# Start-up of the Perceiver kernel: constant loads, PE warm-up, PSUM banks of the first query projection, and the cross-engine order up to the first attention group

A Trainium2 kernel in raw Bass, reviewed for correctness before it was run.

## The reference

~~~python
import numpy as np
import jax
import jax.numpy as jnp
def _softmax(x, axis=-1):
    return jax.nn.softmax(x, axis=axis)
def _gelu(x):
    return jax.nn.gelu(x, approximate=True)
def _silu(x):
    return jax.nn.silu(x)
def _sigmoid(x):
    return jax.nn.sigmoid(x)
def _layernorm(x, axis=-1, eps=1e-05):
    m = jnp.mean(x, axis=axis, keepdims=True)
    v = jnp.var(x, axis=axis, keepdims=True)
    return (x - m) / jnp.sqrt(v + eps)
def _scatter_add(tgt, idx, src, axis=0):
    return tgt.at[idx].add(src)
def _segment_sum(src, seg, n):
    return jax.ops.segment_sum(src, seg, n)
kernel_name = 'mk_perceiver_d1_seqx_r4_ec94cd'
def setup_inputs(seed: int=0):
    np.random.seed(seed)
    _w = jnp.asarray
    def _rec_inputs():
        import jax
        import jax.numpy as jnp
        _rk = jax.random.key(seed)
        x = -0.0002928 + 1 * jax.random.normal(jax.random.fold_in(_rk, 1), (4, 64, 256), jnp.float32)
        _lenS = 64 - jax.random.randint(jax.random.fold_in(_rk, 7), (4,), 0, max(1, 64 // 4) + 1, jnp.int32)
        _lenS2 = 1024 - jax.random.randint(jax.random.fold_in(_rk, 8), (4,), 0, max(1, 1024 // 4) + 1, jnp.int32)
        _ctx_1024P = jax.random.normal(jax.random.fold_in(_rk, 11), (4, 16, 256), jnp.float32)
        _ctx_1024c = jax.random.dirichlet(jax.random.fold_in(_rk, 511), 0.3 * jnp.ones((16,), jnp.float32), (4, 1024))
        _ctx_1024t = jnp.einsum('bsk,bkd->bsd', _ctx_1024c, _ctx_1024P)
        _ctx_1024t = _ctx_1024t * jax.lax.rsqrt(jnp.mean(jnp.square(_ctx_1024t)) + 1e-12) * 0.953939
        ctx_1024 = -1.39393e-06 + 0.999914 * (_ctx_1024t + 0.3 * jax.random.normal(jax.random.fold_in(_rk, 611), (4, 1024, 256), jnp.float32))
        return (x, ctx_1024)
    x, ctx_1024 = _rec_inputs()
    def _L0_xattn_setup():
        import jax, jax.numpy as jnp
        import numpy as np
        HEADS = 16
        DIM_HEAD = 64
        QUERY_DIM = 256
        CTX_DIM = 256
        INNER = HEADS * DIM_HEAD
        key = jax.random.key(seed)
        ks = jax.random.split(key, 7)
        B, N, M = (2, 512, 512)
        s = 0.02
        return {'x': jax.random.normal(ks[0], (B, N, QUERY_DIM), dtype=jnp.float32), 'context': jax.random.normal(ks[1], (B, M, CTX_DIM), dtype=jnp.float32), 'Wq': jax.random.normal(ks[2], (QUERY_DIM, INNER), dtype=jnp.float32) * s, 'Wk': jax.random.normal(ks[3], (CTX_DIM, INNER), dtype=jnp.float32) * s, 'Wv': jax.random.normal(ks[4], (CTX_DIM, INNER), dtype=jnp.float32) * s, 'Wo': jax.random.normal(ks[5], (INNER, QUERY_DIM), dtype=jnp.float32) * s, 'bo': jnp.zeros((QUERY_DIM,), dtype=jnp.float32)}
    _L0_xattn_all = _L0_xattn_setup()
    _L0_xattn_in = {k: v for k, v in _L0_xattn_all.items() if k in ('Wq', 'Wk', 'Wv', 'Wo', 'bo')}
    del _L0_xattn_all
    def _L0_attn_setup():
        import jax, jax.numpy as jnp
        import numpy as np
        B, S, D, H = (2, 512, 256, 16)
        HD = D // H
        EPS = 1e-05
        key = jax.random.key(seed)
        kx, kq, kk, kv, kb = jax.random.split(key, 5)
        sc = 0.02
        return {'x': jax.random.normal(kx, (B, S, D), dtype=jnp.float32), 'Wq': jax.random.normal(kq, (D, D), dtype=jnp.float32) * sc, 'Wk': jax.random.normal(kk, (D, D), dtype=jnp.float32) * sc, 'Wv': jax.random.normal(kv, (D, D), dtype=jnp.float32) * sc, 'rel_bias_table': jax.random.normal(kb, (2 * S - 1, H), dtype=jnp.float32) * sc, 'ln_gamma': jnp.ones((D,), dtype=jnp.float32), 'ln_beta': jnp.zeros((D,), dtype=jnp.float32)}
    _L0_attn_all = _L0_attn_setup()
    _L0_attn_in = {k: v for k, v in _L0_attn_all.items() if k in ('Wq', 'Wk', 'Wv', 'rel_bias_table', 'ln_gamma', 'ln_beta')}
    del _L0_attn_all
    def _L0_ffn_setup():
        import jax, jax.numpy as jnp
        import numpy as np
        B, T, D, H, E, K = (2, 256, 256, 16, 8, 2)
        HS = D // H
        FF = 4 * D
        def layernorm(x, g, b, eps=1e-05):
            m = jnp.mean(x, axis=-1, keepdims=True)
            v = jnp.mean((x - m) ** 2, axis=-1, keepdims=True)
            return (x - m) * jax.lax.rsqrt(v + eps) * g + b
        key = jax.random.key(seed)
        ks = jax.random.split(key, 10)
        s = 0.02
        return {'x': jax.random.normal(ks[0], (B, T, D), jnp.float32), 'Wq': jax.random.normal(ks[1], (H, D, HS), jnp.float32) * s, 'Wk': jax.random.normal(ks[2], (H, D, HS), jnp.float32) * s, 'Wv': jax.random.normal(ks[3], (H, D, HS), jnp.float32) * s, 'gate_W': jax.random.normal(ks[4], (D, E), jnp.float32) * s, 'W1': jax.random.normal(ks[5], (E, D, FF), jnp.float32) * s, 'b1': jnp.zeros((E, FF), jnp.float32), 'W2': jax.random.normal(ks[6], (E, FF, D), jnp.float32) * s, 'b2': jnp.zeros((E, D), jnp.float32), 'ln1_g': jnp.ones((D,), jnp.float32), 'ln1_b': jnp.zeros((D,), jnp.float32), 'ln2_g': jnp.ones((D,), jnp.float32), 'ln2_b': jnp.zeros((D,), jnp.float32)}
    _L0_ffn_all = _L0_ffn_setup()
    _L0_ffn_in = {k: v for k, v in _L0_ffn_all.items() if k in ('Wq', 'Wk', 'Wv', 'gate_W', 'W1', 'b1', 'W2', 'b2', 'ln1_g', 'ln1_b', 'ln2_g', 'ln2_b')}
    del _L0_ffn_all
    return {'x': x, 'ctx_1024': ctx_1024, 'L0_xattn_Wq': _L0_xattn_in['Wq'], 'L0_xattn_Wk': _L0_xattn_in['Wk'], 'L0_xattn_Wv': _L0_xattn_in['Wv'], 'L0_xattn_Wo': _L0_xattn_in['Wo'], 'L0_xattn_bo': _L0_xattn_in['bo'], 'L0_attn_Wq': _L0_attn_in['Wq'], 'L0_attn_Wk': _L0_attn_in['Wk'], 'L0_attn_Wv': _L0_attn_in['Wv'], 'L0_attn_rel_bias_table': _L0_attn_in['rel_bias_table'], 'L0_attn_ln_gamma': _L0_attn_in['ln_gamma'], 'L0_attn_ln_beta': _L0_attn_in['ln_beta'], 'L0_ffn_Wq': _L0_ffn_in['Wq'], 'L0_ffn_Wk': _L0_ffn_in['Wk'], 'L0_ffn_Wv': _L0_ffn_in['Wv'], 'L0_ffn_gate_W': _L0_ffn_in['gate_W'], 'L0_ffn_W1': _L0_ffn_in['W1'], 'L0_ffn_b1': _L0_ffn_in['b1'], 'L0_ffn_W2': _L0_ffn_in['W2'], 'L0_ffn_b2': _L0_ffn_in['b2'], 'L0_ffn_ln1_g': _L0_ffn_in['ln1_g'], 'L0_ffn_ln1_b': _L0_ffn_in['ln1_b'], 'L0_ffn_ln2_g': _L0_ffn_in['ln2_g'], 'L0_ffn_ln2_b': _L0_ffn_in['ln2_b']}
def reference(x, ctx_1024, L0_xattn_Wq, L0_xattn_Wk, L0_xattn_Wv, L0_xattn_Wo, L0_xattn_bo, L0_attn_Wq, L0_attn_Wk, L0_attn_Wv, L0_attn_rel_bias_table, L0_attn_ln_gamma, L0_attn_ln_beta, L0_ffn_Wq, L0_ffn_Wk, L0_ffn_Wv, L0_ffn_gate_W, L0_ffn_W1, L0_ffn_b1, L0_ffn_W2, L0_ffn_b2, L0_ffn_ln1_g, L0_ffn_ln1_b, L0_ffn_ln2_g, L0_ffn_ln2_b):
    import jax
    import jax.numpy as jnp
    def _L0_xattn_ref(x, context, Wq, Wk, Wv, Wo, bo):
        import jax, jax.numpy as jnp
        import numpy as np
        HEADS = 16
        DIM_HEAD = 64
        QUERY_DIM = 256
        CTX_DIM = 256
        INNER = HEADS * DIM_HEAD
        B, N, _ = x.shape
        M = context.shape[1]
        scale = DIM_HEAD ** (-0.5)
        q = (x @ Wq).reshape(B, N, HEADS, DIM_HEAD).transpose(0, 2, 1, 3)
        k = (context @ Wk).reshape(B, M, HEADS, DIM_HEAD).transpose(0, 2, 1, 3)
        v = (context @ Wv).reshape(B, M, HEADS, DIM_HEAD).transpose(0, 2, 1, 3)
        sim = jnp.einsum('bhid,bhjd->bhij', q, k) * scale
        attn = jax.nn.softmax(sim, axis=-1)
        out = jnp.einsum('bhij,bhjd->bhid', attn, v)
        out = out.transpose(0, 2, 1, 3).reshape(B, N, INNER)
        return out @ Wo + bo
    def _L0_attn_ref(x, Wq, Wk, Wv, rel_bias_table, ln_gamma, ln_beta):
        import jax, jax.numpy as jnp
        import numpy as np
        B, S, D, H = (2, 512, 256, 16)
        HD = D // H
        EPS = 1e-05
        bs, seq_len, d_model = x.shape
        scale = d_model ** (-0.5)
        q = jnp.einsum('bsd,ed->bse', x, Wq).reshape(bs, seq_len, H, HD).transpose(0, 2, 1, 3)
        k = jnp.einsum('bsd,ed->bse', x, Wk).reshape(bs, seq_len, H, HD).transpose(0, 2, 1, 3)
        v = jnp.einsum('bsd,ed->bse', x, Wv).reshape(bs, seq_len, H, HD).transpose(0, 2, 1, 3)
        attn = jax.nn.softmax(jnp.einsum('bhqd,bhkd->bhqk', q, k) * scale, axis=-1)
        idx = jnp.arange(seq_len)[:, None] - jnp.arange(seq_len)[None, :] + (seq_len - 1)
        rel_bias = rel_bias_table[idx]
        rel_bias = rel_bias.transpose(2, 0, 1)[None]
        attn = attn + rel_bias
        out = jnp.einsum('bhqk,bhkd->bhqd', attn, v)
        out = out.transpose(0, 2, 1, 3).reshape(bs, seq_len, d_model)
        mu = jnp.mean(out, axis=-1, keepdims=True)
        var = jnp.var(out, axis=-1, keepdims=True)
        out = (out - mu) * jax.lax.rsqrt(var + EPS)
        return out * ln_gamma + ln_beta
    def _L0_ffn_ref(x, Wq, Wk, Wv, gate_W, W1, b1, W2, b2, ln1_g, ln1_b, ln2_g, ln2_b):
        import jax, jax.numpy as jnp
        import numpy as np
        B, T, D, H, E, K = (2, 256, 256, 16, 8, 2)
        HS = D // H
        FF = 4 * D
        def layernorm(x, g, b, eps=1e-05):
            m = jnp.mean(x, axis=-1, keepdims=True)
            v = jnp.mean((x - m) ** 2, axis=-1, keepdims=True)
            return (x - m) * jax.lax.rsqrt(v + eps) * g + b
        b, t, d = x.shape
        q = jnp.einsum('btd,hdf->bhtf', x, Wq)
        k = jnp.einsum('btd,hdf->bhtf', x, Wk)
        v = jnp.einsum('btd,hdf->bhtf', x, Wv)
        wei = jnp.einsum('bhtf,bhsf->bhts', q, k) * d ** (-0.5)
        mask = jnp.tril(jnp.ones((t, t), bool))
        wei = jnp.where(mask, wei, -jnp.inf)
        wei = jax.nn.softmax(wei, axis=-1)
        attn = jnp.einsum('bhts,bhsf->bhtf', wei, v)
        attn = attn.transpose(0, 2, 1, 3).reshape(b, t, d)
        y = x + layernorm(attn, ln1_g, ln1_b)
        flat = y.reshape(-1, d)
        logits = flat @ gate_W
        topv, topi = jax.lax.top_k(logits, K)
        w = jax.nn.softmax(topv, axis=-1)
        combine = jnp.sum(jax.nn.one_hot(topi, E, dtype=flat.dtype) * w[..., None], axis=1)
        h = jax.nn.relu(jnp.einsum('nd,edf->enf', flat, W1) + b1[:, None, :])
        eo = jnp.einsum('enf,efd->end', h, W2) + b2[:, None, :]
        moe = jnp.einsum('ne,end->nd', combine, eo)
        out = y + layernorm(moe.reshape(b, t, d), ln2_g, ln2_b)
        return out
    x = x + _L0_xattn_ref(_layernorm(x, axis=-1), ctx_1024, L0_xattn_Wq, L0_xattn_Wk, L0_xattn_Wv, L0_xattn_Wo, L0_xattn_bo)
    x = x + _L0_attn_ref(_layernorm(x, axis=-1), L0_attn_Wq, L0_attn_Wk, L0_attn_Wv, L0_attn_rel_bias_table, L0_attn_ln_gamma, L0_attn_ln_beta)
    x = x + _L0_ffn_ref(_layernorm(x, axis=-1), L0_ffn_Wq, L0_ffn_Wk, L0_ffn_Wv, L0_ffn_gate_W, L0_ffn_W1, L0_ffn_b1, L0_ffn_W2, L0_ffn_b2, L0_ffn_ln1_g, L0_ffn_ln1_b, L0_ffn_ln2_g, L0_ffn_ln2_b)
    return x
_drawn_inputs = setup_inputs
def setup_inputs(seed=0):
    import zlib
    import numpy as np
    out = dict(_drawn_inputs(seed))
    spreads = {'L0_xattn_bo': (0.0, 0.1),
     'L0_attn_ln_gamma': (1.0, 0.2),
     'L0_attn_ln_beta': (0.0, 0.1),
     'L0_ffn_b1': (0.0, 0.1),
     'L0_ffn_b2': (0.0, 0.1),
     'L0_ffn_ln1_g': (1.0, 0.2),
     'L0_ffn_ln1_b': (0.0, 0.1),
     'L0_ffn_ln2_g': (1.0, 0.2),
     'L0_ffn_ln2_b': (0.0, 0.1)}
    factors = {'L0_xattn_Wq': 4.715, 'L0_xattn_Wk': 4.705, 'L0_ffn_Wq': 3.169}
    for name, (base, spread) in spreads.items():
        noise = np.random.default_rng([zlib.crc32(name.encode()), seed]).standard_normal(out[name].shape)
        drawn = base * np.exp(spread * noise) if base else spread * noise
        out[name] = jnp.asarray(drawn.astype(out[name].dtype))
    for name, factor in factors.items():
        out[name] = (out[name] * factor).astype(out[name].dtype)
    return out
~~~

## The kernel before

This version passed the check below.

Parts that the change does not touch are left out, as marked.

~~~python
from contextlib import ExitStack
import concourse.bass as bass
from concourse import mybir
P = 128
ALU = mybir.AluOpType
ACT = mybir.ActivationFunctionType
F32 = mybir.dt.float32
F32R = mybir.dt.float32r
BF16 = mybir.dt.bfloat16
U32 = mybir.dt.uint32
AX_X = mybir.AxisListType.X
EPS = 1e-5
def perceiver_block(nc, a, out):
    NB, NQ, D = a["x"].shape
    NC_ = a["ctx"].shape[1]
    NT = NB * NQ // P
    KD = D // P
    NH = 16
    INNER = a["xattn_Wq"].shape[1]
    DH = INNER // NH
    NPAIR = NH // 2
    HD = D // NH
    HC = P // HD
    JT = NC_ // P
    ROWS = 512
    TG = ROWS // P
    GB = NH * NQ // ROWS
    NG = GB * NB
    NE, _, FF = a["W1"].shape
    FT = FF // P
    TOK = NB * NQ
    XSCALE = float(DH) ** -0.5
    SSCALE = float(D) ** -0.5
    HEADS_G = ROWS // NQ
    assert (NT, KD, NPAIR, JT, TG, GB, FT, TOK) == (2, 2, 8, 8, 4, 2, 8, 256)
    ctx = ExitStack()
    with ctx:
        def sem(name):
            return ctx.enter_context(nc.semaphore(name))
        def halves(name):
            return [sem(f"{name}_{t}") for t in range(NT)]
        def sb(stack, name, shape, dt=F32):
            return stack.enter_context(nc.sbuf_tensor(name, shape, dt))
        S = ctx.enter_context(nc.psum_tensor("S", [P, 4, 512], F32))
        T = ctx.enter_context(nc.psum_tensor("T", [P, 2, 512], F32))
        U = ctx.enter_context(nc.psum_tensor("U", [P, 2, 512], F32))
        front = (S[:, 0:2, :], T[:, :, :])
        back = (S[:, 2:4, :], U[:, :, :])
        ident = sb(ctx, "ident", [P, P])
        ident_bf = sb(ctx, "ident_bf", [P, P], BF16)
        headmask = sb(ctx, "headmask", [P, HC])
        causal = sb(ctx, "causal", [P, NQ])
        causal_bf = sb(ctx, "causal_bf", [P, NQ], BF16)
        iota8 = sb(ctx, "iota8", [P, NE])
        pw = sb(ctx, "pw", [P, 1])
        xr = sb(ctx, "xr", [P, NT, D])
        xb = sb(ctx, "xb", [P, NT, D])
        xn = sb(ctx, "xn", [P, NT, D])
        xnT = sb(ctx, "xnT", [P, KD, TOK])
        vec = sb(ctx, "vec", [P, 7, D])
        stats = sb(ctx, "stats", [P, NT, 6])
        mv = sb(ctx, "mv", [P, NT, 3])
        rstd = sb(ctx, "rstd", [P, NT])
        self_w = sb(ctx, "self_w", [P, 2, 3, KD, D])
        gate = sb(ctx, "gate", [P, KD, NE])
        b1T = sb(ctx, "b1T", [P, NE, FT])
        b2 = sb(ctx, "b2", [NE, D])
        biasT = sb(ctx, "biasT", [P, NPAIR, NQ])
        small = sb(ctx, "small", [P, NT, 8, 8])
        mx8i = sb(ctx, "mx8i", [P, NT, 8], U32)
        cw = sb(ctx, "cw", [P, NT, NE])
        cT = sb(ctx, "cT", [NE, TOK])
        negmax = sb(ctx, "negmax", [P, 2, TG])
        rowsum = sb(ctx, "rowsum", [P, 2, TG])
        rowinv = sb(ctx, "rowinv", [P, 2, TG])
        ra = ExitStack()
        ctxT_hi = sb(ra, "ctxT_hi", [P, KD, NC_], F32R)
        ctxT_lo = sb(ra, "ctxT_lo", [P, KD, NC_], F32R)
        qp_hi = sb(ra, "qp_hi", [P, 2, KD, ROWS], F32R)
        qp_lo = sb(ra, "qp_lo", [P, 2, KD, ROWS], F32R)
        WkT = sb(ra, "WkT", [P, NPAIR, D])
        probs = sb(ra, "probs", [P, 2, TG, NC_])
        ctx_hi = sb(ra, "ctx_hi", [P, JT, D], F32R)
        ctx_lo = sb(ra, "ctx_lo", [P, JT, D], F32R)
# ... lines 85 to 87 left out
        pT_lo = sb(ra, "pT_lo", [P, 4, ROWS], F32R)
        Wq = sb(ra, "Wq", [P, KD, INNER])
        Qblk = sb(ra, "Qblk", [P, NB, NPAIR, 2, NQ])
        UT = sb(ra, "UT", [P, KD, NH, TOK])
        Wv = Wq
        OT = Qblk[:, :, :, :, :].rearrange("p b h c q -> p (b h c q)")[:, 0:NPAIR * TOK].rearrange(
            "p (r t) -> p r t", r=NPAIR)
        Wo = ctxT_raw[:, :, :].rearrange("p k n -> p (k n)").rearrange("p (r d) -> p r d", r=NPAIR)
        ra.close()
        rd = ExitStack()
        Vblk = sb(rd, "Vblk", [P, NB, NPAIR, 2, HD + 1])
        qT = sb(rd, "qT", [P, KD, TOK])
        kblk = sb(rd, "kblk", [P, KD, NB, HC, NQ])
        E = sb(rd, "E", [P, NT, NH, NQ])
        PT = sb(rd, "PT", [P, NT, NPAIR, P])
# ... lines 103 to 105 left out
        rc = ExitStack()
        hT_hi = sb(rc, "hT_hi", [P, 2, FT, TOK], F32R)
        hT_lo = sb(rc, "hT_lo", [P, 2, FT, TOK], F32R)
        h32 = sb(rc, "h32", [P, 4, 2, TOK])
        Wraw = [None, None]
        Wraw[0] = sb(rc, "Wraw_0", [P, 2, KD * FF])
        y = sb(rc, "y", [P, NT, D])
        xin = sb(rc, "xin", [P, NT, D])
        fin = sb(rc, "fin", [P, NT, D])
        acc = sb(rc, "acc", [P, NT, D])
        yT = sb(rc, "yT", [P, KD, TOK])
        yT_hi = sb(rc, "yT_hi", [P, KD, TOK], F32R)
        yT_lo = sb(rc, "yT_lo", [P, KD, TOK], F32R)
        Wraw[1] = sb(rc, "Wraw_1", [P, 2, KD * FF])
        Whi = sb(rc, "Whi", [P, 2, 2, KD * FF], F32R)
        Wlo = sb(rc, "Wlo", [P, 2, 2, KD * FF], F32R)
        rc.close()
        in_x = sem("in_x")
        in_const = sem("in_const")
        in_Wq = sem("in_Wq")
        in_WkT = sem("in_WkT")
        in_vec = sem("in_vec")
        in_ctxT = sem("in_ctxT")
        in_ctx = sem("in_ctx")
        in_Wv = sem("in_Wv")
        in_Wo = sem("in_Wo")
        in_later = sem("in_later")
        in_W1 = [sem(f"in_W1_{i}") for i in range(2)]
        in_W2 = [sem(f"in_W2_{i}") for i in range(2)]
        stored = sem("stored")
        qblk_zero = sem("qblk_zero")
        q_mm = sem("q_mm")
        q_a = sem("q_a")
        q_v = sem("q_v")
        qp_mm = sem("qp_mm")
        qp_hi_ok = sem("qp_hi_ok")
# ... lines 142 to 213 left out
        def f(t):
            return t.bitcast(F32)
        def bc(t, dim, n):
            t = t.unsqueeze(dim)
            return t.broadcast_to([*t.shape[:dim], n, *t.shape[dim + 1:]])
        ctx_v = a["ctx"].rearrange("b (j p) d -> b p j d", p=P)
        ctxT_v = a["ctxT"].rearrange("b (k p) n -> b p k n", p=P)
        W1_v = a["W1"].rearrange("e (k p) f -> e p k f", p=P)
        W2_v = a["W2"].rearrange("e (f p) d -> e p f d", p=P)
        x_v = a["x"].rearrange("b q d -> (b q) d").rearrange("(t p) d -> p t d", p=P)
        out_v = out.rearrange("b q d -> (b q) d").rearrange("(t p) d -> p t d", p=P)
        block = ctx.enter_context(nc.Block())
        @block.sync
        def _(sp):
            sp.dma_start(xr[:, :, :], x_v).then_inc(in_x, 16)
            for dst, name in ((ident, "ident"), (headmask, "headmask"), (causal, "causal"), (iota8, "iota8")):
                sp.dma_start(dst[:, :], a[name]).then_inc(in_const, 16)
            sp.dma_start(Wq[:, :, :], a["xattn_Wq"].rearrange("(k p) n -> p k n", p=P)).then_inc(in_Wq, 16)
            sp.dma_start(WkT[:, :, :], a["xattn_WkT"].rearrange("(r p) d -> p r d", p=P)).then_inc(in_WkT, 16)
            sp.dma_start(ctxT_raw[:, :, :], ctxT_v[0]).then_inc(in_ctxT, 16)
            sp.dma_start(ctx_raw[:, :, :], ctx_v[0][:, 0:JT // 2, :]).then_inc(in_ctx, 16)
            for i, name in enumerate(("bo", "gamma", "beta", "g1", "b1n", "g2", "b2n")):
                sp.dma_start(vec[:, i, :], a[name].partition_broadcast(P)).then_inc(in_vec, 16)
            sp.wait_ge(q_mm, 4)
            sp.dma_start(Wv[:, :, :], a["xattn_Wv"].rearrange("(k p) n -> p k n", p=P)).then_inc(in_Wv, 16)
            for s in range(2):
                for i, name in enumerate(("q", "k", "v")):
                    sp.dma_start(self_w[:, s, i, :, :],
                                 a[f"self{s}_{name}"].rearrange("(k p) n -> p k n", p=P)).then_inc(in_later, 16)
            sp.dma_start(gate[:, :, :], a["gate"].rearrange("(k p) n -> p k n", p=P)).then_inc(in_later, 16)
            sp.dma_start(b1T[:, :, :], a["b1"].rearrange("p (e f) -> p e f", e=NE)).then_inc(in_later, 16)
# ... lines 245 to 247 left out
            sp.dma_start(ctx_raw[:, :, :], ctx_v[0][:, JT // 2:JT, :]).then_inc(in_ctx, 16)
            with sp.Fori(0, NB - 1) as b:
                sp.wait_ge(ctxT_lo_ok, b * 4 + 4)
                sp.dma_start(ctxT_raw[:, :, :], ctxT_v[bass.ds(b + 1, 1)].rearrange("o p k n -> p (o k) n")
                             ).then_inc(in_ctxT, 16)
                for half in range(2):
                    sp.wait_ge(ctx_lo_ok, b * JT + JT + half * (JT // 2))
                    sp.dma_start(ctx_raw[:, :, :],
                                 ctx_v[bass.ds(b + 1, 1), :, half * (JT // 2):(half + 1) * (JT // 2), :].rearrange(
                                     "o p j d -> p (o j) d")).then_inc(in_ctx, 16)
            sp.wait_ge(ctxT_lo_ok, 4 * NB)
            sp.dma_start(Wo, a["xattn_Wo"].rearrange("(r p) d -> p r d", p=P)).then_inc(in_Wo, 16)
            def load_expert(i, e, m):
# ... lines 261 to 283 left out
        def _(pe):
            mm = nc.tensor.matmul
            def passes3(dst, l_hi, l_lo, r_hi, r_lo, start, stop):
                mm(dst, l_hi, r_hi, start=start, stop=False)
                mm(dst, l_hi, r_lo, start=False, stop=False)
                return mm(dst, l_lo, r_hi, start=False, stop=stop)
            def transpose_rows(t, src, dst, ready):
                for k in range(KD):
                    last = nc.tensor.transpose(dst[:, k * P:(k + 1) * P], src[:, t, k * P:(k + 1) * P], ident[:, :])
                last.then_inc(ready, 1)
            def absorbed_query(g, b, par):
                for k in range(KD):
                    for r in range(TG):
                        pair = TG * g + r
                        last = mm(S[:, 2 * par + k, r * P:(r + 1) * P], WkT[:, pair, k * P:(k + 1) * P],
                                  Qblk[:, b, pair, :, :] if isinstance(b, int) else
                                  Qblk[:, bass.ds(b, 1), pair, :, :].rearrange("p o c q -> p (o c) q"),
                                  start=True, stop=True)
                last.then_inc(qp_mm, 1)
            def scores(gp, r, par, half):
# ... lines 304 to 310 left out
            def transpose_probs(gp, j):
                for r in range(TG):
                    last = nc.tensor.transpose(T[:, j % 2, r * P:(r + 1) * P], probs[:, gp, r, j * P:(j + 1) * P],
                                               ident[:, :])
                last.then_inc(tr_ok, 1)
            def attend(G, b, j):
# ... lines 317 to 325 left out
            def group(b, g, ahead):
                G = b * GB + g
                gp, nxt, nb = g, 1 - g, b + g
                par = (G + 1) % 2 if isinstance(G, int) else (g + 1) % 2
                pe.wait_ge(norm_ok, G * TG + TG)
                transpose_probs(gp, 0)
                transpose_probs(gp, 1)
# ... lines 333 to 336 left out
                attend(G, b, 1)
                for r in range(TG):
                    transpose_probs(gp, r + 3)
                    if ahead:
                        if r == 0:
                            pe.wait_ge(qp_lo_ok, G + 2)
                            pe.wait_ge(ctxT_lo_ok, nb * 4 + 2)
                        if r >= 2:
                            pe.wait_ge(exp_ok, G * TG + (TG + r - 1))
                        scores(nxt, r, (par + 1 + r) % 2, 0)
                        if r == 0:
                            pe.wait_ge(ctxT_lo_ok, nb * 4 + 4)
                        scores(nxt, r, (par + 1 + r) % 2, 1)
                    attend(G, b, r + 2)
                transpose_probs(gp, 7)
                attend(G, b, 6)
                attend(G, b, 7)
            pe.wait_ge(in_const, 64)
            for t in range(NT):
                pe.wait_ge(xn_ok[t], 1)
                transpose_rows(t, xn, T[:, t, :], xnT_mm[t])
            pe.wait_ge(in_Wq, 16)
            for t in range(NT):
                pe.wait_ge(xnT_ok[t], 1)
            for pair in range(NPAIR):
                for k in range(KD):
                    last = mm(S[:, pair // 2, (pair % 2) * TOK:(pair % 2 + 1) * TOK],
                              Wq[:, k, pair * P:(pair + 1) * P], xnT[:, k, :], start=(k == 0), stop=(k == KD - 1))
                if pair % 2:
                    last.then_inc(q_mm, 1)
            pe.wait_ge(in_WkT, 16)
            pe.wait_ge(q_a, 4)
            pe.wait_ge(q_v, 4)
            absorbed_query(0, 0, 0)
            pe.wait_ge(qp_lo_ok, 1)
            pe.wait_ge(ctxT_lo_ok, 2)
            for r in range(TG):
                if r >= 2:
                    pe.wait_ge(exp_ok, r - 1)
                scores(0, r, (1 + r) % 2, 0)
                if r == 0:
                    pe.wait_ge(ctxT_lo_ok, 4)
                scores(0, r, (1 + r) % 2, 1)
            with pe.Fori(0, NB - 1) as b:
                group(b, 0, True)
                group(b, 1, True)
            group(NB - 1, 0, True)
            def heads_T(t):
                pe.wait_ge(in_Wv, 16)
                pe.wait_ge(ut_a, (t + 1) * NG // 2 + 1)
                pe.wait_ge(ut_v, (t + 1) * NG // 2 + 1)
                for h in range(NH):
                    pair, c = h // 2, h % 2
                    for k in range(KD):
                        last = mm(front[t][c * DH:(c + 1) * DH, pair // 4, (pair % 4) * P:(pair % 4 + 1) * P],
                                  Wv[:, k, h * DH:(h + 1) * DH], UT[:, k, h, t * P:(t + 1) * P],
                                  start=(k == 0), stop=(k == KD - 1))
                    if h % 8 == 7:
                        last.then_inc(o_mm[t], 1)
            def out_product(t):
                pe.wait_ge(in_Wo, 16)
                pe.wait_ge(o_a[t], 1)
                pe.wait_ge(o_v[t], 1)
                for pair in range(NPAIR):
                    last = mm(back[t][:, 0, 0:D], OT[:, pair, t * P:(t + 1) * P], Wo[:, pair, :],
                              start=(pair == 0), stop=(pair == NPAIR - 1))
                last.then_inc(wo_mm[t], 1)
            def rows_T(s, t):
                pe.wait_ge(xn_ok[t], s + 2)
                transpose_rows(t, xn if s == 0 else xin, back[t][:, 1, :], xnT_mm[t])
            def projections(s, t):
# ... lines 408 to 411 left out
                for i in range(2):
                    for c in range(KD):
                        for k in range(KD):
                            dst = back[t][:, 0, 0:P] if (i, c) == (1, 0) else \
                                front[t][:, 0, (i + c) * P:(i + c + 1) * P]
                            last = mm(dst, self_w[:, s, i, k, c * P:(c + 1) * P], xnT[:, k, tok],
                                      start=(k == 0), stop=(k == KD - 1))
                last.then_inc(qk_mm[t], 1)
                for i in range(2):
                    b = 2 * t + i
                    for k in range(KD):
                        for c in range(2):
                            last = mm(front[t][c * NQ:(c + 1) * NQ, 1, i * D:(i + 1) * D],
                                      xnT[:, k, b * NQ:(b + 1) * NQ], self_w[:, s, 2, k, :],
                                      start=(k == 0), stop=(k == KD - 1), skip_group_check=True)
                last.then_inc(v_mm[t], 1)
            def self_scores(s, t):
                pe.wait_ge(sq_ok[t], s + 1)
                for c in range(KD):
                    pe.wait_ge((kb_v, kb_a)[c][t], s + 1)
                    if s == 1:
                        pe.wait_ge(cbf_ok, 1)
                        mm(back[t][:, c, :], ident_bf[:, :], bc(causal_bf[:, :], 1, HC), start=True, stop=False,
                           skip_group_check=True)
                    for i in range(2):
                        b = 2 * t + i
                        last = mm(back[t][i * NQ:(i + 1) * NQ, c, :], qT[:, c, b * NQ:(b + 1) * NQ],
                                  kblk[:, c, b, :, :], start=(s == 0), stop=True, skip_group_check=True)
                last.then_inc(sc_mm[t], 1)
            def transpose_exps(s, t):
                pe.wait_ge(vb_a[t], s + 1)
                pe.wait_ge(vb_v[t], s + 1)
                pe.wait_ge(sexp_ok[t], s + 1)
                for pair in range(NPAIR):
                    last = nc.tensor.transpose(front[t][:, pair // 4, (pair % 4) * P:(pair % 4 + 1) * P],
                                               E[:, t, 2 * pair:2 * pair + 2, :], ident[:, :])
                last.then_inc(str_mm[t], 1)
            def times_v(t, n, weights):
# ... lines 450 to 455 left out
            def bias_product(t):
                times_v(t, 1, lambda i, pair: biasT[:, pair, :]).then_inc(bv_mm[t], 1)
            def self_out(s, t):
                pe.wait_ge(pt_a[t], s + 1)
                pe.wait_ge(pt_v[t], s + 1)
                times_v(t, 0, lambda i, pair: PT[:, t, pair, i * NQ:(i + 1) * NQ]).then_inc(ao_mm[t], 1)
            def y_T(t):
                pe.wait_ge(y_ok[t], 1)
                transpose_rows(t, y, back[t][:, 1, :], yT_mm)
            G = NG - 1
            pe.wait_ge(norm_ok, G * TG + TG)
            transpose_probs(1, 0)
            transpose_probs(1, 1)
# ... lines 469 to 510 left out
            def hidden(e, i, f2):
# ... lines 512 to 515 left out
                for ft in (2 * f2, 2 * f2 + 1):
                    for k in range(KD):
                        w = slice(k * FF + ft * P, k * FF + (ft + 1) * P)
                        last = passes3(S[:, f2, (ft % 2) * TOK:(ft % 2 + 1) * TOK], Whi[:, i, 0, w], Wlo[:, i, 0, w],
                                       yT_hi[:, k, :], yT_lo[:, k, :], k == 0, k == KD - 1)
                last.then_inc(h_mm, 1)
            def expert_out(e, i, f2):
                dst = (T, U)[i]
                pe.wait_ge(h_lo_ok, e * 4 + (f2 + 1))
                if f2 == 0:
                    pe.wait_ge(w_lo_ok, e * 8 + 8)
                    pe.wait_ge(acc_ok, e * NT + NT)
                for t in range(NT):
                    for ft in (2 * f2, 2 * f2 + 1):
                        w = slice(ft * D, (ft + 1) * D)
                        l_hi = hT_hi[:, i, ft, t * P:(t + 1) * P]
                        l_lo = hT_lo[:, i, ft, t * P:(t + 1) * P]
                        last = passes3(dst[:, t, 0:D], l_hi, l_lo, Whi[:, i, 1, w], Wlo[:, i, 1, w],
                                       ft == 0, ft == FT - 1)
                last.then_inc(eo_mm, 1)
# ... lines 536 to 539 left out
            for t in range(NT):
                for k in range(KD):
                    last = mm(U[:, t, 0:NE], yT[:, k, t * P:(t + 1) * P], gate[:, k, :],
                              start=(k == 0), stop=(k == KD - 1))
                last.then_inc(lg_mm, 1)
# ... lines 545 to 560 left out
            for t in range(NT):
                last = nc.tensor.transpose(S[0:NE, 0, t * P:(t + 1) * P], cw[:, t, :], ident[:, :])
            last.then_inc(cT_mm, 1)
            expert_out(NE - 1, 1, 0)
            pe.wait_ge(cT_ok, 1)
            for t in range(NT):
                last = mm(S[:, 1, t * D:(t + 1) * D], cT[:, t * P:(t + 1) * P], b2[:, :], start=True, stop=True)
            last.then_inc(b2_mm, 1)
            for f2 in range(1, 4):
                expert_out(NE - 1, 1, f2)
        @block.scalar
        def _(act):
            def copy(dst, src, scale=1.0):
                return nc.scalar.activation(dst, src, ACT.Copy, scale=scale)
            def rows_T(stage, t, src):
                act.wait_ge(xnT_mm[t], stage + 1)
                copy(xnT[:, :, t * P:(t + 1) * P],
                     src[:, 0:D].rearrange("p (k q) -> p k q", k=KD)).then_inc(xnT_ok[t], 1)
            act.sem_inc(ut_a, 1)
            for t in range(NT):
                rows_T(0, t, T[:, t, :])
            act.wait_ge(qblk_zero, 1)
            def queries(n):
                act.wait_ge(q_mm, n + 1)
                copy(Qblk[0:DH, :, 2 * n:2 * n + 2, 0, :].rearrange("p b r q -> p r b q"),
                     S[0:DH, n, :].rearrange("p (r b q) -> p r b q", r=2, b=NB)).then_inc(q_a, 1)
            for n in range(3):
                queries(n)
            def split_query(G, gp, par):
                act.wait_ge(qp_mm, G + 1)
                copy(qp_hi[:, gp, :, :], S[:, 2 * par:2 * par + 2, :], XSCALE).then_inc(qp_hi_ok, 1)
            def split_ctxT(b):
                act.wait_ge(in_ctxT, b * 16 + 16)
                if not isinstance(b, int) or b > 0:
                    act.wait_ge(sim_ok, b * (GB * TG))
                for n in range(4):
                    k, c = n % 2, n // 2
                    copy(ctxT_hi[:, k, c * 512:(c + 1) * 512],
                         ctxT_raw[:, k, c * 512:(c + 1) * 512]).then_inc(ctxT_hi_ok, 1)
            def exponentials(G, gp, r, par):
                act.wait_ge(max_ok, G * TG + (r + 1))
                nc.scalar.activation(probs[:, gp, r, :], S[:, 2 * par:2 * par + 2, :].rearrange("p a n -> p (a n)"),
                                     ACT.Exp, bias=negmax[:, gp, r:r + 1],
                                     accum_out=rowsum[:, gp, r:r + 1]).then_inc(exp_ok, 1)
            def split_probs(G, j):
                act.wait_ge(tr_ok, G * JT + (j + 1))
                copy(pT_hi[:, j % 4, :], T[:, j % 2, :]).then_inc(pT_hi_ok, 1)
            def group(b, g, ahead):
                G = b * GB + g
                nxt = 1 - g
                par = (G + 1) % 2 if isinstance(G, int) else (g + 1) % 2
                split_probs(G, 0)
                split_probs(G, 1)
                if ahead:
                    split_query(G + 1, nxt, par)
                if ahead and g == 1:
                    split_ctxT(b + 1)
                split_probs(G, 2)
                split_probs(G, 3)
                for r in range(TG):
                    if r < 3:
                        if ahead:
                            exponentials(G + 1, nxt, r, (par + 1 + r) % 2)
                        split_probs(G, r + 4)
                    else:
                        split_probs(G, 7)
                        if ahead:
                            exponentials(G + 1, nxt, r, (par + 1 + r) % 2)
                act.wait_ge(av_ok, G * JT + JT)
                copy(UT[:, 0, g * HEADS_G:(g + 1) * HEADS_G,
                        b * NQ:(b + 1) * NQ] if isinstance(b, int) else
                     UT[:, 0, g * HEADS_G:(g + 1) * HEADS_G, bass.ds(b * NQ, NQ)],
                     U[:, 0, :].rearrange("p (h q) -> p h q", h=HEADS_G)).then_inc(ut_a, 1)
            split_ctxT(0)
            queries(3)
            split_query(0, 0, 0)
            for r in range(TG):
                exponentials(0, 0, r, (1 + r) % 2)
            with act.Fori(0, NB - 1) as b:
                group(b, 0, True)
                group(b, 1, True)
            group(NB - 1, 0, True)
            def heads_T(t):
                act.wait_ge(o_mm[t], 1)
                copy(OT[:, 0:4, t * P:(t + 1) * P],
                     front[t][:, 0, :].rearrange("p (r t) -> p r t", r=4)).then_inc(o_a[t], 1)
            def split_weights(e, i, m):
                n16 = (e - i) * 8 + 16 if not isinstance(e, int) else (e // 2) * 16 + 16
                act.wait_ge((in_W1, in_W2)[m][i], n16)
                if isinstance(e, int) and e == 0 and m == 0:
                    act.wait_ge(wo_mm[1], 1)
# ... lines 652 to 659 left out
            def query_T(s, t):
                act.wait_ge(qk_mm[t], s + 1)
                copy(qT[:, :, t * P:(t + 1) * P],
                     front[t][:, 0, 0:TOK].rearrange("p (c t) -> p c t", c=KD)).then_inc(sq_ok[t], 1)
            def keys_values(s, t):
                for h in range(HC):
                    last = copy(kblk[:, 1, 2 * t:2 * t + 2, h, :],
                                front[t][:, 0, 2 * P:3 * P].rearrange("p (b q) -> p b q", b=2), headmask[:, h:h + 1])
                last.then_inc(kb_a[t], 1)
                act.wait_ge(v_mm[t], s + 1)
                act.wait_ge(vzero, 3)
                copy(Vblk[0:NQ, 2 * t:2 * t + 2, :, 0, 0:HD],
                     front[t][0:NQ, 1, :].rearrange("p (b r c e) -> p b r c e", b=2, r=NPAIR, c=2)[:, :, :, 0, :]
                     ).then_inc(vb_a[t], 1)
            def self_exp(s, t):
# ... lines 675 to 679 left out
            G = NG - 1
# ... lines 681 to 690 left out
            act.wait_ge(av_ok, G * JT + JT)
            copy(UT[:, 0, HEADS_G:2 * HEADS_G, (NB - 1) * NQ:NB * NQ],
                 U[:, 0, :].rearrange("p (h q) -> p h q", h=HEADS_G)).then_inc(ut_a, 1)
            self_exp(0, 0)
# ... lines 695 to 715 left out
            def relu(e, i, f2):
# ... lines 717 to 719 left out
                for c in range(2):
                    ft = 2 * f2 + c
                    bias = b1T[:, e, ft:ft + 1] if isinstance(e, int) else b1T[:, bass.ds(e, 1), ft]
                    last = nc.scalar.activation(h32[:, f2, c, :], S[:, f2, c * TOK:(c + 1) * TOK], ACT.Relu,
                                                bias=bias)
                last.then_inc(relu_ok, 1)
# ... lines 726 to 750 left out
            act.wait_ge(cT_mm, 1)
            copy(cT[:, :], S[0:NE, 0, 0:TOK]).then_inc(cT_ok, 1)
        @block.vector
        def _(dve):
# ... lines 755 to 760 left out
            def statistics(t, src):
                link(nc.vector.bn_stats(stats[:, t, :], src))
                link(nc.vector.bn_aggr(mv[:, t, 0:2], stats[:, t, :]))
                nc.vector.tensor_scalar(mv[:, t, 2:3], mv[:, t, 1:2], EPS, None, ALU.add).then_inc(mv_ok, 1)
            def centred(n, t, src, dst):
                dve.wait_ge(rstd_ok, n + 1)
                return nc.vector.tensor_scalar(dst, src, mv[:, t, 0:1], rstd[:, t:t + 1], sub, ALU.mult)
            def scaled_residual(n, t, src, scale, dst):
                link(nc.vector.scalar_tensor_tensor(out=src, in0=src, scalar=mv[:, t, 0:1], in1=scale, op0=sub,
                                                    op1=ALU.mult))
                dve.wait_ge(rstd_ok, n + 1)
                return nc.vector.scalar_tensor_tensor(out=dst, in0=src, scalar=rstd[:, t:t + 1], in1=xb[:, t, :],
                                                      op0=ALU.mult, op1=ALU.add)
            dve.sem_inc(ut_v, 1)
            dve.wait_ge(in_x, 16)
            for t in range(NT):
                statistics(t, xr[:, t, :])
            for t in range(NT):
                centred(t, t, xr[:, t, :], xn[:, t, :]).then_inc(xn_ok[t], 1)
            dve.wait_ge(in_const, 64)
            nc.vector.tensor_copy(ident_bf[:, :], ident[:, :])
            nc.vector.tensor_copy(causal_bf[:, :], causal[:, :]).then_inc(cbf_ok, 1)
            def split_ctxT(b):
                for n in range(4):
                    k, c = n % 2, n // 2
                    w = slice(c * 512, (c + 1) * 512)
                    dve.wait_ge(ctxT_hi_ok, b * 4 + (n + 1))
                    nc.vector.tensor_tensor(ctxT_lo[:, k, w], ctxT_raw[:, k, w], f(ctxT_hi[:, k, w]),
                                            sub).then_inc(ctxT_lo_ok, 1)
            dve.wait_ge(qblk_zero, 1)
            for n in range(4):
                if n == 3:
                    split_ctxT(0)
                dve.wait_ge(q_mm, n + 1)
                nc.vector.tensor_copy(Qblk[DH:P, :, 2 * n:2 * n + 2, 1, :].rearrange("p b r q -> p r b q"),
                                      S[DH:P, n, :].rearrange("p (r b q) -> p r b q", r=2, b=NB)).then_inc(q_v, 1)
            def split_query(G, gp, par):
                dve.wait_ge(qp_hi_ok, G + 1)
                nc.vector.scalar_tensor_tensor(out=qp_lo[:, gp, :, :], in0=S[:, 2 * par:2 * par + 2, :],
                                               scalar=XSCALE, in1=f(qp_hi[:, gp, :, :]), op0=ALU.mult,
                                               op1=sub).then_inc(qp_lo_ok, 1)
            def row_max(G, gp, r, par):
                dve.wait_ge(sim_ok, G * TG + (r + 1))
                nc.vector.tensor_reduce(out=negmax[:, gp, r:r + 1],
                                        in_=S[:, 2 * par:2 * par + 2, :].rearrange("p a n -> p (a n)"),
                                        axis=AX_X, op=ALU.max, negate=True).then_inc(max_ok, 1)
            def row_scale(G, gp, r):
                dve.wait_ge(exp_ok, G * TG + (r + 1))
                nc.vector.reciprocal(rowinv[:, gp, r:r + 1], rowsum[:, gp, r:r + 1]).then_inc(inv_ok, 1)
                dve.wait_ge(inv_ok, G * TG + (r + 1))
                nc.vector.tensor_scalar(probs[:, gp, r, :], probs[:, gp, r, :], rowinv[:, gp, r:r + 1], None,
                                        ALU.mult).then_inc(norm_ok, 1)
# ... lines 813 to 816 left out
            def group(b, g, ahead):
                G = b * GB + g
# ... lines 819 to 822 left out
                if ahead:
                    split_query(G + 1, nxt, par)
                if ahead and g == 1:
                    split_ctxT(b + 1)
                split_probs(G, 2)
                split_probs(G, 3)
                for r in range(TG):
                    if ahead:
                        row_max(G + 1, nxt, r, (par + 1 + r) % 2)
                    split_probs(G, r + 4)
                    if ahead:
                        row_scale(G + 1, nxt, r)
                dve.wait_ge(av_ok, G * JT + JT)
                nc.vector.tensor_copy(UT[:, 1, g * HEADS_G:(g + 1) * HEADS_G,
                                         b * NQ:(b + 1) * NQ] if isinstance(b, int) else
                                      UT[:, 1, g * HEADS_G:(g + 1) * HEADS_G, bass.ds(b * NQ, NQ)],
                                      U[:, 1, :].rearrange("p (h q) -> p h q", h=HEADS_G)).then_inc(ut_v, 1)
            split_query(0, 0, 0)
            for r in range(TG):
                row_max(0, 0, r, (1 + r) % 2)
                row_scale(0, 0, r)
            with dve.Fori(0, NB - 1) as b:
                group(b, 0, True)
                group(b, 1, True)
            group(NB - 1, 0, True)
            def heads_T(t):
                dve.wait_ge(o_mm[t], 2)
                nc.vector.tensor_copy(OT[:, 4:8, t * P:(t + 1) * P],
                                      front[t][:, 1, :].rearrange("p (r t) -> p r t", r=4)).then_inc(o_v[t], 1)
            def first_residual(t):
                dve.wait_ge(xb_ok, NT)
                dve.wait_ge(wo_mm[t], 1)
                link(nc.vector.tensor_tensor(xr[:, t, :], back[t][:, 0, 0:D], xb[:, t, :], ALU.add))
                statistics(t, xr[:, t, :])
            def keys_values(s, t):
                dve.wait_ge(qk_mm[t], s + 1)
                nc.vector.tensor_tensor(kblk[:, 0, 2 * t:2 * t + 2, :, :],
                                        bc(back[t][:, 0, 0:P].rearrange("p (b q) -> p b q", b=2), 2, HC),
                                        bc(bc(headmask[:, :], 1, 2), 3, NQ), ALU.mult).then_inc(kb_v[t], 1)
                dve.wait_ge(v_mm[t], s + 1)
                dve.wait_ge(vzero, 3)
                nc.vector.tensor_copy(
                    Vblk[NQ:P, 2 * t:2 * t + 2, :, 1, 0:HD],
                    front[t][NQ:P, 1, :].rearrange("p (b r c e) -> p b r c e", b=2, r=NPAIR, c=2)[:, :, :, 1, :]
                ).then_inc(vb_v[t], 1)
            def shift(s, t):
# ... lines 869 to 895 left out
            G = NG - 1
# ... lines 897 to 1002 left out
        def _(pool):
# ... lines 1004 to 1033 left out
            for t in range(NT):
                nc.gpsimd.tensor_tensor(xb[:, t, :], xr[:, t, :], vec[:, 0, :], ALU.add).then_inc(xb_ok, 1)
            def split_weights(e, m, pieces=range(4)):
                for n in pieces:
                    w = slice(n * 512, (n + 1) * 512)
                    pool.wait_ge(w_hi_ok, e * 8 + m * 4 + n + 1)
                    nc.gpsimd.tensor_tensor(Wlo[:, e, m, w], Wraw[e][:, m, w], f(Whi[:, e, m, w]),
                                            ALU.subtract).then_inc(w_lo_ok, 1)
            pool.wait_ge(sim_ok, NG * TG)
            nc.gpsimd.memset(Vblk[:, :, :, :, :], 0.0).then_inc(vzero, 1)
            pool.wait_ge(vzero, 1)
# ... lines 1045 to 1079 left out
def _layouts(np, x, ctx_1024, L0_xattn_Wq, L0_xattn_Wk, L0_xattn_Wv, L0_xattn_Wo, L0_xattn_bo, L0_attn_Wq,
# ... lines 1081 to 1092 left out
    return {
# ... lines 1094 to 1104 left out
        "iota8": np.tile(np.arange(ne, dtype=np.float32), (128, 1)),
    }
def kernel(**inputs):
# ... lines 1108 to 1114 left out
    for name, v in laid.items():
        arrays[f"in_{name}"] = v
        args[name] = nc.dram_tensor(f"in_{name}", v.shape, mybir.dt.from_np(v.dtype), kind="ExternalInput").ap()
    out = nc.dram_tensor("out_x", laid["x"].shape, F32, kind="ExternalOutput").ap()
# ... lines 1119 to 1122 left out
~~~

## The change

The change shortens the prologue before the attention loop. The identity gets its own semaphore, so PE can start early with ten warm-up matmuls and the input transposes. The query projection moves to banks S2, S3, T0 and T1, so the first absorbed query can go into S0 and S1 once half of the heads are copied out, with the other half projected behind it. ScalarE and VectorE interleave the context split, the query split and the copies to match, and each row's scaling is delayed by one row, behind the next row's maximum.

~~~diff
--- before.py
+++ after.py
@@ -45,8 +45,9 @@
         T = ctx.enter_context(nc.psum_tensor("T", [P, 2, 512], F32))
         U = ctx.enter_context(nc.psum_tensor("U", [P, 2, 512], F32))
         front = (S[:, 0:2, :], T[:, :, :])
         back = (S[:, 2:4, :], U[:, :, :])
+        query_bank = (S[:, 2, :], S[:, 3, :], T[:, 0, :], T[:, 1, :])
         ident = sb(ctx, "ident", [P, P])
         ident_bf = sb(ctx, "ident_bf", [P, P], BF16)
         headmask = sb(ctx, "headmask", [P, HC])
         causal = sb(ctx, "causal", [P, NQ])
@@ -120,8 +121,9 @@
         Whi = sb(rc, "Whi", [P, 2, 2, KD * FF], F32R)
         Wlo = sb(rc, "Wlo", [P, 2, 2, KD * FF], F32R)
         rc.close()
         in_x = sem("in_x")
+        in_ident = sem("in_ident")
         in_const = sem("in_const")
         in_Wq = sem("in_Wq")
         in_WkT = sem("in_WkT")
         in_vec = sem("in_vec")
@@ -225,9 +227,10 @@
         block = ctx.enter_context(nc.Block())
         @block.sync
         def _(sp):
             sp.dma_start(xr[:, :, :], x_v).then_inc(in_x, 16)
-            for dst, name in ((ident, "ident"), (headmask, "headmask"), (causal, "causal"), (iota8, "iota8")):
+            sp.dma_start(ident[:, :], a["ident"]).then_inc(in_ident, 16)
+            for dst, name in ((headmask, "headmask"), (causal, "causal"), (iota8, "iota8")):
                 sp.dma_start(dst[:, :], a[name]).then_inc(in_const, 16)
             sp.dma_start(Wq[:, :, :], a["xattn_Wq"].rearrange("(k p) n -> p k n", p=P)).then_inc(in_Wq, 16)
             sp.dma_start(WkT[:, :, :], a["xattn_WkT"].rearrange("(r p) d -> p r d", p=P)).then_inc(in_WkT, 16)
             sp.dma_start(ctxT_raw[:, :, :], ctxT_v[0]).then_inc(in_ctxT, 16)
@@ -350,25 +353,32 @@
                     attend(G, b, r + 2)
                 transpose_probs(gp, 7)
                 attend(G, b, 6)
                 attend(G, b, 7)
-            pe.wait_ge(in_const, 64)
+            pe.wait_ge(in_ident, 16)
+            for n in range(10):
+                mm(U[:, 0, 0:P], ident[:, :], ident[:, :], start=True, stop=True)
             for t in range(NT):
                 pe.wait_ge(xn_ok[t], 1)
                 transpose_rows(t, xn, T[:, t, :], xnT_mm[t])
             pe.wait_ge(in_Wq, 16)
             for t in range(NT):
                 pe.wait_ge(xnT_ok[t], 1)
-            for pair in range(NPAIR):
-                for k in range(KD):
-                    last = mm(S[:, pair // 2, (pair % 2) * TOK:(pair % 2 + 1) * TOK],
-                              Wq[:, k, pair * P:(pair + 1) * P], xnT[:, k, :], start=(k == 0), stop=(k == KD - 1))
-                if pair % 2:
-                    last.then_inc(q_mm, 1)
+            def queries(n):
+                for i in range(2):
+                    pair = 2 * n + i
+                    for k in range(KD):
+                        last = mm(query_bank[n][:, i * TOK:(i + 1) * TOK], Wq[:, k, pair * P:(pair + 1) * P],
+                                  xnT[:, k, :], start=(k == 0), stop=(k == KD - 1))
+                last.then_inc(q_mm, 1)
+            queries(0)
+            queries(1)
             pe.wait_ge(in_WkT, 16)
-            pe.wait_ge(q_a, 4)
-            pe.wait_ge(q_v, 4)
+            pe.wait_ge(q_a, 2)
+            pe.wait_ge(q_v, 2)
             absorbed_query(0, 0, 0)
+            queries(2)
+            queries(3)
             pe.wait_ge(qp_lo_ok, 1)
             pe.wait_ge(ctxT_lo_ok, 2)
             for r in range(TG):
                 if r >= 2:
@@ -376,8 +386,10 @@
                 scores(0, r, (1 + r) % 2, 0)
                 if r == 0:
                     pe.wait_ge(ctxT_lo_ok, 4)
                 scores(0, r, (1 + r) % 2, 1)
+            pe.wait_ge(q_a, 4)
+            pe.wait_ge(q_v, 4)
             with pe.Fori(0, NB - 1) as b:
                 group(b, 0, True)
                 group(b, 1, True)
             group(NB - 1, 0, True)
@@ -582,19 +594,19 @@
             act.wait_ge(qblk_zero, 1)
             def queries(n):
                 act.wait_ge(q_mm, n + 1)
                 copy(Qblk[0:DH, :, 2 * n:2 * n + 2, 0, :].rearrange("p b r q -> p r b q"),
-                     S[0:DH, n, :].rearrange("p (r b q) -> p r b q", r=2, b=NB)).then_inc(q_a, 1)
-            for n in range(3):
+                     query_bank[n][0:DH, :].rearrange("p (r b q) -> p r b q", r=2, b=NB)).then_inc(q_a, 1)
+            for n in range(2):
                 queries(n)
             def split_query(G, gp, par):
                 act.wait_ge(qp_mm, G + 1)
                 copy(qp_hi[:, gp, :, :], S[:, 2 * par:2 * par + 2, :], XSCALE).then_inc(qp_hi_ok, 1)
-            def split_ctxT(b):
+            def split_ctxT(b, pieces=range(4)):
                 act.wait_ge(in_ctxT, b * 16 + 16)
                 if not isinstance(b, int) or b > 0:
                     act.wait_ge(sim_ok, b * (GB * TG))
-                for n in range(4):
+                for n in pieces:
                     k, c = n % 2, n // 2
                     copy(ctxT_hi[:, k, c * 512:(c + 1) * 512],
                          ctxT_raw[:, k, c * 512:(c + 1) * 512]).then_inc(ctxT_hi_ok, 1)
             def exponentials(G, gp, r, par):
@@ -630,11 +642,13 @@
                 copy(UT[:, 0, g * HEADS_G:(g + 1) * HEADS_G,
                         b * NQ:(b + 1) * NQ] if isinstance(b, int) else
                      UT[:, 0, g * HEADS_G:(g + 1) * HEADS_G, bass.ds(b * NQ, NQ)],
                      U[:, 0, :].rearrange("p (h q) -> p h q", h=HEADS_G)).then_inc(ut_a, 1)
-            split_ctxT(0)
+            split_ctxT(0, range(2))
+            split_query(0, 0, 0)
+            split_ctxT(0, range(2, 4))
+            queries(2)
             queries(3)
-            split_query(0, 0, 0)
             for r in range(TG):
                 exponentials(0, 0, r, (1 + r) % 2)
             with act.Fori(0, NB - 1) as b:
                 group(b, 0, True)
@@ -776,25 +790,24 @@
             for t in range(NT):
                 statistics(t, xr[:, t, :])
             for t in range(NT):
                 centred(t, t, xr[:, t, :], xn[:, t, :]).then_inc(xn_ok[t], 1)
-            dve.wait_ge(in_const, 64)
+            dve.wait_ge(in_const, 48)
             nc.vector.tensor_copy(ident_bf[:, :], ident[:, :])
             nc.vector.tensor_copy(causal_bf[:, :], causal[:, :]).then_inc(cbf_ok, 1)
-            def split_ctxT(b):
-                for n in range(4):
+            def split_ctxT(b, pieces=range(4)):
+                for n in pieces:
                     k, c = n % 2, n // 2
                     w = slice(c * 512, (c + 1) * 512)
                     dve.wait_ge(ctxT_hi_ok, b * 4 + (n + 1))
                     nc.vector.tensor_tensor(ctxT_lo[:, k, w], ctxT_raw[:, k, w], f(ctxT_hi[:, k, w]),
                                             sub).then_inc(ctxT_lo_ok, 1)
             dve.wait_ge(qblk_zero, 1)
-            for n in range(4):
-                if n == 3:
-                    split_ctxT(0)
+            def queries(n):
                 dve.wait_ge(q_mm, n + 1)
                 nc.vector.tensor_copy(Qblk[DH:P, :, 2 * n:2 * n + 2, 1, :].rearrange("p b r q -> p r b q"),
-                                      S[DH:P, n, :].rearrange("p (r b q) -> p r b q", r=2, b=NB)).then_inc(q_v, 1)
+                                      query_bank[n][DH:P, :].rearrange("p (r b q) -> p r b q", r=2, b=NB)
+                                      ).then_inc(q_v, 1)
             def split_query(G, gp, par):
                 dve.wait_ge(qp_hi_ok, G + 1)
                 nc.vector.scalar_tensor_tensor(out=qp_lo[:, gp, :, :], in0=S[:, 2 * par:2 * par + 2, :],
                                                scalar=XSCALE, in1=f(qp_hi[:, gp, :, :]), op0=ALU.mult,
@@ -836,12 +849,20 @@
                 nc.vector.tensor_copy(UT[:, 1, g * HEADS_G:(g + 1) * HEADS_G,
                                          b * NQ:(b + 1) * NQ] if isinstance(b, int) else
                                       UT[:, 1, g * HEADS_G:(g + 1) * HEADS_G, bass.ds(b * NQ, NQ)],
                                       U[:, 1, :].rearrange("p (h q) -> p h q", h=HEADS_G)).then_inc(ut_v, 1)
+            queries(0)
+            queries(1)
+            split_ctxT(0, range(2))
             split_query(0, 0, 0)
-            for r in range(TG):
+            split_ctxT(0, range(2, 4))
+            queries(2)
+            queries(3)
+            row_max(0, 0, 0, 1)
+            for r in range(1, TG):
                 row_max(0, 0, r, (1 + r) % 2)
-                row_scale(0, 0, r)
+                row_scale(0, 0, r - 1)
+            row_scale(0, 0, TG - 1)
             with dve.Fori(0, NB - 1) as b:
                 group(b, 0, True)
                 group(b, 1, True)
             group(NB - 1, 0, True)
~~~

## The check

The check is the build for the chip, then a run in the instruction-level simulator with its race detector on. The run must end, and the outputs must be finite and agree with the reference within bounds. The ways it can end:

A. it passes
B. a data race: two accesses to the same memory (SBUF, PSUM or DRAM) that nothing orders, a PSUM bank conflict among them
C. a semaphore race: a wait that different increments can meet, or an increment or clear that is not ordered with a wait and can change what the wait sees
D. deadlock or hang: instructions wait on each other for ever, whether the build finds the cycle, the simulator stops, or the run times out
E. NaN or inf turns up in an output or on the way
F. wrong values: finite, but they differ from the reference by more than the check allows
G. a read of memory that was never written or still holds another tile's data, or an access out of bounds
H. the build refuses the kernel: no space, an operand or instruction that the hardware rules do not allow, or a check of the builder such as low-precision accumulation
I. the chip stops the program with an error

## The review, before the run

**Constants (highest risk).** `ident` now signals `in_ident`, and `in_const` covers only `headmask`, `causal` and `iota8`, so its total is 48. PE waits `in_ident, 16` before it reads `ident`.

VectorE also reads it: `nc.vector.tensor_copy(ident_bf[:, :], ident[:, :])`. The only new wait ahead of that copy is `dve.wait_ge(in_const, 48)`. Before the change, 64 included the identity's own 16.

An indirect edge would have to come from PE, the only engine that waits on `in_ident`. VectorE's earlier waits are `in_x`, its own links and `rstd_ok`. PE's first increment is `xnT_mm`, which itself follows `xn_ok` from VectorE. The first PE-to-VectorE wait, `q_mm`, comes after the copy. No semaphore path therefore runs from the `ident` DMA to this read.

What remains is order on the SP queue, where `ident` is issued before the other three. The Trainium skill, "DMA: Bandwidth & Descriptors", says that DMAs on one queue are not ordered in their writes and that the completion semaphore is the ordering to use. The same page makes the semaphore write strongly ordered behind earlier writes of its SDMA engine. All four loads span 128 partitions and should use the same 16 engines, so the bytes are probably right in practice. A detector that works from each DMA's own semaphore would still report a DMA write against a VectorE read.

**Other constants.** ScalarE reads `headmask` in `keys_values`. PE waits `q_v, 2`, which VectorE signals after `in_const, 48`, so that path holds. No shown line still waits for 64.

**PSUM banks.**
- The warm-up writes U0, which nobody reads before `attend` starts its own group there.
- T0 and T1 hold the transposes. `xnT_ok` of both halves is waited before `queries(2)` and `queries(3)` write them.
- S2 and S3 hold queries 0 and 1. `q_a, 2` and `q_v, 2` precede the row 0 scores, which have parity 1 and use S2/S3.
- S0 and S1 hold the absorbed query. `qp_lo_ok, 1` precedes the row 1 scores, and VectorE's split follows `qp_hi_ok`, so both readers are done.
- T0 and T1 are reused by `transpose_probs` after `q_a, 4` and `q_v, 4`, placed before the loop.
- ScalarE reads partitions 0–63 and VectorE 64–127 of a query bank, which are different quadrants.

**Query data.** Group 0 needs pairs 0..3, which are copies 0 and 1. Pairs 4..7 are first used inside `group`, after the waits for 4. Wv overwrites Wq only after `q_mm, 4`, when `queries(3)` has read it.

**Deadlock.**
- ScalarE runs copies 0 and 1, context pieces 0 and 1, the query split, pieces 2 and 3, copies 2 and 3, then the exponentials. VectorE follows the same order.
- `qp_mm` 1 needs only counts of 2 and `in_WkT`. `q_mm` 3 and 4 follow it without another wait. `ctxT_lo_ok` reaches 2, then 4.
- VectorE's `row_max` 2 needs `sim_ok` 3, PE then needs `exp_ok` 1, and that needs `max_ok` 1, already given. `row_max` 3 needs `exp_ok` 2, which needs `max_ok` 2, also given. No cycle.

**Row pipeline.** `row_max(r)` and the exponential of r−1 use opposite parities, so their banks differ. `max_ok`, `inv_ok` and `norm_ok` still count 1 to 4 in order. `row_scale` touches only SBUF and waits for its own `exp_ok`.

**Numerics, shapes, space.** The products and start/stop flags are the same. `query_bank[n]` is a [128, 512] view used like `S[:, n, :]`. No SBUF tensor is added, and one more semaphore is.

The place that deserves the least trust is VectorE's copy of `ident` behind a wait that no longer covers it.

A: 0.24
B: 0.67
C: 0.02
D: 0.03
E: 0.01
F: 0.01
G: 0.01
H: 0.01
I: 0.00

Forecast: B

## The result

The version passed the check.

## Which parts matter

Each of these was run through the same check:

- the change without its part at lines 229 to 354 (from `for dst, name in ((ident, "ident"), (headmask, "headmask"), (causal, "`) of the kernel before: failed with a semaphore race ("SemaphoreRace: DVE (I-2440) waits for semaphore $102 in_const >= 48, which can be met by SP (I-53) (incremented it to 16), SP (I-54) (incremented it to 32), SP (I-55) (incremented it to 48) and also by SP (I-54) (incremented it to 32), SP (I-55) (incremented it to 48), SP (I-56) (incremented it to 64): on hardware the wait may pass after either.")
- the change without its part at lines 361 to 380 (from `for pair in range(NPAIR):`) of the kernel before: read memory that it had not written, or went out of bounds ("RuntimeError: Attempt to read data for psum tensor S (id: 1) accessed memory that's uninitialized")
- the change without its part at lines 780 to 843 (from `dve.wait_ge(in_const, 64)`) of the kernel before: deadlocked ("DeadlockException: Deadlock detected! / simulate(): machine quiescent with 62 timeline(s) still parked — deadlock: /   core 0 I-1876: parked on SemWait { wait: SyncWait { sync_type: semaphore, id: 120, ant_name: Some("qp_mm"), wait_mode: sem_ge_imm, wait_value: Some(1), wait_reg: None }, receive_overhead_ns: 8 }")

## Why

**The identity read by VectorE.** `nc.vector.tensor_copy(ident_bf[:, :], ident[:, :])` stands right behind `dve.wait_ge(in_const, 48)`, while the identity now signals `in_ident`. The only wait on that new semaphore is PE's. No semaphore path in the printed code leads from it to VectorE before the copy.

The order comes from the DMA side. SP issues `ident` first and then `headmask`, `causal` and `iota8`, each into a tile of 128 partitions. The Trainium skill's "DMA: Bandwidth & Descriptors" says such a transfer uses all 16 SDMA engines, that each ring is consumed in order, and that a semaphore increment lands after every earlier write of its engine. The three later loads give 3 × 16 = 48, so a full 48 means that every engine posted its increments behind its share of `ident`.

The run reported nothing here. It does not show whether the detector credits that order or does not look for it.

Two slips would spoil this (not run). Issuing `ident` after the other three would remove the cover. So would covering loads that all use fewer engines than `ident` does.

**The count.** The wait must equal the whole total. With the old four loads on `in_const` kept and VectorE still waiting for 48, the run failed with a semaphore race, because 48 could be met by different loads. Keeping VectorE's old code deadlocked. The first wait of the restored part, `in_const, 64`, cannot be met by 48. VectorE then never signals `q_v`, PE stops at `q_v, 2` before `absorbed_query(0, 0, 0)`, and a wait for `qp_mm` 1 stays parked, as the message shows. That run also restored VectorE's old order, but the count alone is enough to stop it.

**The bank map.** PE writes and ScalarE and VectorE read through one tuple, `query_bank`. With PE's part left out, PE's first signal stood for S0 while the readers went to S2, and the run failed on uninitialised memory in `S`. The three engines must change together.

**Reuse of banks.**
- S2/S3: `q_a, 2` and `q_v, 2` come before `absorbed_query`, and so before the row 0 scores of parity 1.
- S0/S1: `qp_lo_ok, 1` comes before the row 1 scores. VectorE's split waits for `qp_hi_ok`, so both readers have finished.
- T0/T1: PE waits `xnT_ok` of both halves before any query, so the transposes have been read. The `q_a, 4` and `q_v, 4` before the loop protect the last two copies. Putting those waits ahead of `queries(2)` would deadlock (not run), since counts 3 and 4 come only from those products.
- U0: the warm-up products have no reader.

**The new order.** ScalarE gives `ctxT_hi_ok` 1 and 2, `qp_hi_ok` 1, then 3 and 4. VectorE consumes them in the same order. PE issues `queries(2)` and `queries(3)` after `absorbed_query` without a further wait.

VectorE's `row_max` 2 needs `sim_ok` 3. For that PE needs `exp_ok` 1, which waits for `max_ok` 1, given earlier in VectorE's order. `row_max` 3 likewise rests on `max_ok` 2. The delayed `row_scale` of rows 0 and 1 stands ahead of `row_max` 2 and 3 in VectorE's order, but it waits for the same `exp_ok` 1 and 2, so it adds no cycle.

**Numerics.** The query products keep their operands and start/stop flags; their destinations and their place in the order move.

**Not settled.** ScalarE's part was not left out on its own. No run isolates the delayed row scaling, the warm-up, or `ident` without its place in the queue.

## On a chip

The simulator pass does not by itself show that `ident` has landed on the chip when VectorE copies it. That rests on the strongly ordered semaphore write of the DMA skill page, together with `ident` being issued first on the queue and all four loads using the same 16 engines. Whether the ten warm-up products save time is not shown by any run.

## The review in hindsight

The review forecast B and the version passed. The step that went wrong is "A detector that works from each DMA's own semaphore would still report a DMA write against a VectorE read." It assumed how the detector models DMA order, and nothing printed says that.

The review already held the facts for an order: `ident` issued first on SP, four 128-partition loads, the same 16 engines, and semaphore writes behind earlier writes of the engine. It stopped at "so the bytes are probably right in practice". Carrying on, 48 is the entire total of the three later loads, so every engine has posted behind its part of `ident`. The page's warning that plain data writes are unordered does not contradict that, because the wait is on completion increments.

The code could not tell which model the detector uses, so doubt was fair, but 0.67 was too much. The count of 48, the bank reuse and the deadlock trace were right. The runs with parts left out bear out the count and the bank map; none of them tests the reuse of banks or the row pipeline.

## What to carry to other kernels

When a load moves to its own semaphore, list every engine that reads its tile and recount the old semaphore's total. A wait above the total hangs, and a wait below it can be met by different loads if they are in flight together. Where a reader is left with only a later load's semaphore, check issue order, queue, the set of SDMA engines and that the wait is for the full count; a wait on the load's own semaphore is the plainer guard. When a PSUM bank map changes, change the writer and all readers together.
